# A change to a kernel

A Trainium2 kernel in Tile for eight cores. Each change is traced through the code before it is run; then its result is given, and at the end why.

## The inputs

From the reference program:

~~~python
kernel_name = 'mk_adaln_d1_jaxref_r8_f70f1d'
~~~

The reference program's inputs, by name, type and shape, before any split over the cores:

~~~text
L0_attn_q: bfloat16 [16, 256, 128]
L0_attn_Wq: bfloat16 [128, 128]
L0_attn_bq: bfloat16 [128]
L0_attn_Wk: bfloat16 [128, 128]
L0_attn_bk: bfloat16 [128]
L0_attn_Wv: bfloat16 [128, 128]
L0_attn_bv: bfloat16 [128]
L0_attn_Wo: bfloat16 [128, 128]
L0_attn_bo: bfloat16 [128]
L0_attn_rel_table: bfloat16 [129, 8]
L0_ffn_rw1: bfloat16 [128, 512]
L0_ffn_rb1: bfloat16 [512]
L0_ffn_rw2: bfloat16 [512, 8]
L0_ffn_rb2: bfloat16 [8]
L0_ffn_w1: bfloat16 [8, 128, 512]
L0_ffn_b1: bfloat16 [8, 512]
L0_ffn_w2: bfloat16 [8, 512, 128]
L0_ffn_b2: bfloat16 [8, 128]
L0_c: bfloat16 [16, 128]
L0_wmod: bfloat16 [128, 768]
~~~

## The kernel

This version passes the check below.

~~~python
import numpy as np
import ml_dtypes
import concourse.bass as bass
from concourse import mybir
AF = mybir.ActivationFunctionType
OP = mybir.AluOpType
F32 = mybir.dt.float32
BF = mybir.dt.bfloat16
CORES = ("core_a", "core_b", "hbm")
EPS = 1e-5
def input_shard_spec():
    return {"L0_attn_q": (CORES, None, None), "L0_c": (CORES, None)}
def _consts():
    p = np.arange(128)
    ident = np.eye(128, dtype=np.float32)
    maskq = (p[:, None] // 8 == np.arange(16)[None, :]).astype(np.float32)
    maskb = np.repeat(maskq, 32, axis=1)
    expand = np.zeros((128, 16, 8, 4), np.float32)
    for h in range(16):
        for d in range(8):
            expand[h * 8 + d, h, d, :] = 1.0
    maskr = (3 - (p[:, None] % 4) == np.arange(4)[None, :]).astype(np.float32)
    allc = np.concatenate([ident, expand.reshape(128, 512), maskr, maskb], axis=1)
    return allc.astype(ml_dtypes.bfloat16)
def kernel(tc, ins, outs):
    nc = tc.nc
    x, c = ins["L0_attn_q"], ins["L0_c"]
    cb_np = _consts()
    NCB = cb_np.shape[1]
    cb_d = nc.inline_tensor(cb_np, name="const_bf")
    sync, act, pool, dve, pe = nc.sync, nc.scalar, nc.gpsimd, nc.vector, nc.tensor
    ISQ = float(1.0 / np.sqrt(8.0))
    with tc.sbuf_pool(name="sb", bufs=1) as sb, tc.sbuf_pool(name="wk", bufs=2) as wk, \
            tc.psum_pool(name="psS", bufs=3) as psS, tc.psum_pool(name="psM", bufs=2) as psM, \
            tc.tile_pool(name="dr", bufs=1, space=bass.MemoryType.DRAM) as dr:
        def S_(name):
            return psS.tile([128, 1024], F32, name=name, tag="S")
        def M_(name, dt=F32, cols=512):
            return psM.tile([128, cols], dt, name=name, tag="M")
        def T_(name, shape, dt=F32):
            return sb.tile(shape, dt, name=name)
        act.preload_act_table_set("natural_log_exp_and_others")
        xt = T_("xt", [128, 2, 2, 128], BF)
        sync.dma_start(out=xt[:], in_=x[:, :, :].rearrange("b (p t) e -> p b t e", t=2))
        cT_in = T_("cT_in", [128, 2], BF)
        bqkv = T_("bqkv", [128, 3], BF)
        relT = T_("relT", [8, 129], BF)
        cb = T_("cb", [128, NCB], BF)
        wmod = T_("wmod", [128, 768], BF)
        wq, wkk, wv, wo = (T_(n, [128, 128], BF) for n in ("wq", "wkk", "wv", "wo"))
        with nc.allow_non_contiguous_dma(reason="small transposed tables"):
            act.dma_start(out=relT[:], in_=ins["L0_attn_rel_table"][:, :].rearrange("r d -> d r"))
            act.dma_start(out=cT_in[:], in_=c[:, :].rearrange("b e -> e b"))
            sync.dma_start(out=wmod[:], in_=ins["L0_wmod"][:, :])
            act.dma_start(out=cb[:], in_=cb_d[:, :])
            for i, n in enumerate(("bq", "bk", "bv")):
                sync.dma_start(out=bqkv[:, i:i + 1], in_=ins["L0_attn_" + n][:].rearrange("(e o) -> e o", o=1))
        for t, n in ((wq, "Wq"), (wkk, "Wk"), (wv, "Wv"), (wo, "Wo")):
            sync.dma_start(out=t[:], in_=ins["L0_attn_" + n][:, :])
        bo_row = T_("bo_row", [1, 128], BF)
        sync.dma_start(out=bo_row[:], in_=ins["L0_attn_bo"][:].rearrange("(o e) -> o e", o=1))
        b1x = T_("b1x", [128, 9, 128], BF)
        for cc in range(4):
            sync.dma_start(out=b1x[32 * cc:32 * cc + 1, 0:8, :],
                           in_=ins["L0_ffn_b1"][:, 128 * cc:128 * cc + 128].rearrange("(o k) f -> o k f", o=1))
            sync.dma_start(out=b1x[32 * cc:32 * cc + 1, 8, :],
                           in_=ins["L0_ffn_rb1"][128 * cc:128 * cc + 128].rearrange("(o f) -> o f", o=1))
        b2 = T_("b2", [8, 128], BF)
        sync.dma_start(out=b2[:], in_=ins["L0_ffn_b2"][:, :])
        rb2 = T_("rb2", [1, 8], BF)
        sync.dma_start(out=rb2[:], in_=ins["L0_ffn_rb2"][:].rearrange("(o e) -> o e", o=1))
        rw1 = T_("rw1", [128, 512], BF)
        sync.dma_start(out=rw1[:], in_=ins["L0_ffn_rw1"][:, :])
        rw2 = T_("rw2", [128, 4, 8], BF)
        sync.dma_start(out=rw2[:], in_=ins["L0_ffn_rw2"][:, :].rearrange("(c p) e -> p c e", p=128))
        w1 = T_("w1", [128, 8, 512], BF)
        w2 = T_("w2", [128, 8, 4, 128], BF)
        for e in range(0, 8, 2):
            sync.dma_start(out=w1[:, e:e + 2, :], in_=ins["L0_ffn_w1"][e:e + 2, :, :].rearrange("k e f -> e k f"))
            sync.dma_start(out=w2[:, e:e + 2], in_=ins["L0_ffn_w2"][e:e + 2, :, :].rearrange("k (c p) f -> p k c f", p=128))
        ident = cb[:, 0:128]
        expand = cb[:, 128:640].rearrange("p (h r) -> p h r", h=16)
        maskr = cb[:, 640:644]
        maskb = cb[:, 644:1156].rearrange("p (h n) -> p h n", h=16)
        epsT = T_("epsT", [128, 1])
        dve.memset(epsT[:], EPS)
        ones = T_("ones", [128, 512], BF)
        pool.memset(ones[:], 1.0)
        vA = T_("vA", [128, 4, 16, 9], BF)
        pool.memset(vA[:], 1.0)
        zz = T_("zz", [8, 192], BF)
        pool.memset(zz[:], 0.0)
        rext = T_("rext", [8, 512], BF)
        relF = T_("relF", [8, 2])
        act.activation(relF[:, 0:1], relT[:, 0:1], AF.Copy)
        act.activation(relF[:, 1:2], relT[:, 128:129], AF.Copy)
        act.activation(rext[:, 191:320], relT[:, :], AF.Copy)
        act.activation(rext[:, 0:191], zz[:, 0:191], AF.Identity, bias=relF[:, 0:1])
        act.activation(rext[:, 320:512], zz[:], AF.Identity, bias=relF[:, 1:2])
        rext_d = dr.tile([8, 512], BF, name="rext_d")
        act.dma_start(out=rext_d[:], in_=rext[:])
        MW = 496
        Mt = T_("Mt", [128, MW], BF)
        src = rext_d[:]
        for g in range(4):
            sk = bass.AP(tensor=src.tensor, offset=src.offset + 4 * g, ap=[[512, 8], [1, 4], [1, MW]])
            (act if g % 2 else sync).dma_start(out=Mt[32 * g:32 * g + 32, :], in_=sk)
        def ln_stats(src, n, name):
            st = T_(name + "_st", [128, n, 6])
            mv = T_(name + "_mv", [128, n, 2])
            for t in range(n):
                dve.bn_stats(st[:, t], src[:, t])
            for t in range(n):
                dve.bn_aggr(mv[:, t], st[:, t])
            rs = T_(name + "_rs", [128, n])
            act.activation(rs[:], mv[:, :, 1], AF.Ln, bias=epsT[:])
            act.activation(rs[:], rs[:], AF.Exp, scale=-0.5)
            return mv, rs
        xf = xt[:].rearrange("p b t e -> p (b t) e")
        mv1, rs1 = ln_stats(xf, 4, "ln1")
        xn = T_("xn", [128, 4, 128], BF)
        for t in range(4):
            dve.tensor_scalar(xn[:, t], xf[:, t], mv1[:, t, 0:1], rs1[:, t:t + 1], op0=OP.subtract, op1=OP.mult)
        sg = T_("sg", [128, 2])
        act.activation(sg[:], cT_in[:], AF.Exp, scale=-1.0)
        dve.tensor_scalar(sg[:], sg[:], 1.0, None, op0=OP.add)
        dve.reciprocal(sg[:], sg[:])
        sc = T_("sc", [128, 2], BF)
        dve.tensor_tensor(sc[:], sg[:], cT_in[:], op=OP.mult)
        pm = M_("pm")
        for i, k in enumerate((0, 1, 3, 4)):
            pe.matmul(pm[:, 2 * i:2 * i + 2], lhsT=wmod[:, 128 * k:128 * k + 128], rhs=sc[:], start=True, stop=True)
        modc = T_("modc", [128, 4, 2])
        dve.tensor_copy(modc[:], pm[:, 0:8].rearrange("p (k b) -> p k b", k=4))
        dve.tensor_scalar(modc[:, 1::2], modc[:, 1::2], 1.0, None, op0=OP.add)
        bqF = T_("bqF", [128, 3])
        dve.tensor_copy(bqF[:], bqkv[:])
        bkc = T_("bkc", [128, 1])
        dve.tensor_scalar(bkc[:], bqF[:, 1:2], ISQ, None, op0=OP.mult)
        pT = M_("pT", BF, 1024)
        for t in range(4):
            pe.transpose(pT[:, t * 128:(t + 1) * 128], xn[:, t], ident)
        hT = T_("hT", [128, 512], BF)
        for b in range(2):
            dve.tensor_scalar(hT[:, 256 * b:256 * b + 256].rearrange("e (p t) -> e t p", t=2),
                              pT[:, 256 * b:256 * b + 256].rearrange("e (t p) -> e t p", t=2),
                              modc[:, 1, b:b + 1], modc[:, 0, b:b + 1], op0=OP.mult, op1=OP.add)
        pq = M_("pq")
        pe.matmul(pq[:], lhsT=wq[:], rhs=hT[:], start=True, stop=True)
        qT = T_("qT", [128, 4, 4, 32], BF)
        pqv = pq[:].rearrange("p (k a q c) -> p k q a c", k=4, a=8, q=4)
        for g in range(4):
            o, i_ = qT[:, :, g].rearrange("p k (a c) -> p k a c", c=4), pqv[:, :, 3 - g]
            if g % 2 == 0:
                dve.tensor_scalar(o, i_, bqF[:, 0:1], None, op0=OP.add)
            else:
                act.activation(o, i_, AF.Identity, bias=bqF[:, 0:1])
        pk = M_("pk")
        pe.matmul(pk[:], lhsT=wkk[:], rhs=hT[:], start=True, stop=True)
        kT = T_("kT", [128, 512], BF)
        act.activation(kT[:], pk[:], AF.Identity, bias=bkc[:], scale=ISQ)
        qB = T_("qB", [128, 4, 4, 16, 32], BF)
        def mask_q(k):
            dve.tensor_tensor(qB[:, k], qT[:, k].unsqueeze(2).to_broadcast([128, 4, 16, 32]),
                              maskb.unsqueeze(1).to_broadcast([128, 4, 16, 32]), op=OP.mult)
        qR = T_("qR", [128, 16, 32, 4], BF)
        mask_q(0)
        for hh in range(2):
            pr = S_("pr")
            for h8 in range(8):
                for g in range(4):
                    pe.matmul(pr[32 * g:32 * g + 32, h8 * 128:(h8 + 1) * 128], lhsT=expand[:, hh * 8 + h8, :],
                              rhs=qT[:, :, g], start=True, stop=True, tile_position=(0, 32 * g))
            for j in range(2):
                dve.tensor_tensor(
                    qR[:, hh * 8 + 4 * j:hh * 8 + 4 * j + 4].rearrange("p h n c -> p (h n) c"),
                    pr[:, 512 * j:512 * j + 512].rearrange("p (n c) -> p n c", c=4),
                    maskr.unsqueeze(1).to_broadcast([128, 128, 4]), op=OP.mult)
        pvv = M_("pvv")
        for i in range(4):
            pe.matmul(pvv[:, i * 128:(i + 1) * 128], lhsT=hT[:, i * 128:(i + 1) * 128], rhs=wv[:], start=True, stop=True)
        dve.tensor_copy(vA[:, :, :, 0:8], pvv[:].rearrange("p (i h d) -> p i h d", i=4, h=16))
        for k in range(1, 4):
            mask_q(k)
        cT = T_("cT", [128, 512], BF)
        eTs = {}
        def unit(k, jh, gp):
            b, ah = k // 2, k % 2
            if (jh, gp) == (0, 0):
                eTs[k] = wk.tile([128, 2, 16, 4, 32], BF, name="eT")
            sp = S_("sp")
            for j in range(2):
                pe.matmul(sp[:, 512 * j:512 * j + 512], lhsT=kT[:, b * 256 + jh * 128:b * 256 + jh * 128 + 128],
                          rhs=qB[:, k, gp * 2 + j].rearrange("p h n -> p (h n)"), start=True, stop=False)
            for a in range(8):
                t0 = jh * 128 - 16 * (8 * ah + a) + 240
                for j in range(2):
                    g = gp * 2 + j
                    ov = sp[:, 512 * j:512 * j + 512].rearrange("p (h a c) -> p h a c", h=16, a=8)
                    pe.matmul(ov[:, :, a, :], lhsT=Mt[32 * g:32 * g + 32, t0:t0 + 128],
                              rhs=qR[32 * g:32 * g + 32, :, k * 8 + a, :],
                              start=False, stop=(a == 7), tile_position=(32 * g, 0))
            act.activation(eTs[k][:, jh, :, 2 * gp:2 * gp + 2, :].rearrange("p h g n -> p g h n"),
                           sp[:].rearrange("p (g h n) -> p g h n", g=2, h=16), AF.Exp)
        def context(k):
            b, eT = k // 2, eTs[k]
            pc = M_("pc")
            for h in range(16):
                for jh in range(2):
                    pe.matmul(pc[:, 9 * h:9 * h + 9], lhsT=eT[:, jh, h].rearrange("p g n -> p (g n)"),
                              rhs=vA[:, 2 * b + jh, h, :], start=(jh == 0), stop=(jh == 1))
            pcv = pc[:, 0:144].rearrange("p (h k) -> p h k", k=9)
            rc = wk.tile([128, 16], F32, name="rc")
            dve.reciprocal(rc[:], pcv[:, :, 8])
            cn = wk.tile([128, 16, 8], BF, name="cn")
            dve.tensor_tensor(cn[:], pcv[:, :, 0:8], rc[:].unsqueeze(2).to_broadcast([128, 16, 8]), op=OP.mult)
            pct = M_("pct", BF, 1024)
            pe.transpose(pct[:, 0:128], cn[:].rearrange("p h d -> p (h d)"), ident)
            cTv = cT[:, k * 128:k * 128 + 128].rearrange("p (a q c) -> p q a c", a=8, q=4)
            pcs = pct[:, 0:128].rearrange("p (g a c) -> p g a c", g=4, a=8)
            for g in range(4):
                dve.tensor_scalar(cTv[:, 3 - g], pcs[:, g], bqF[:, 2:3], None, op0=OP.add)
        gate = T_("gate", [128, 2, 2, 128])
        wog = T_("wog", [128, 2, 128], BF)
        bog = T_("bog", [1, 2, 128], BF)
        rgb = T_("rgb", [128, 2, 128])
        def gates():
            scr = T_("scr", [128, 2, 128], BF)
            pool.tensor_copy(scr[:], sc[:].unsqueeze(2).to_broadcast([128, 2, 128]))
            pg = M_("pg")
            for b in range(2):
                for i, k in enumerate((2, 5)):
                    pe.matmul(pg[:, (i * 2 + b) * 128:(i * 2 + b + 1) * 128], lhsT=scr[:, b, :],
                              rhs=wmod[:, 128 * k:128 * k + 128], start=True, stop=True)
            graw, gs, gneg = T_("graw", [128, 512]), T_("gs", [128, 512]), T_("gneg", [128, 512])
            dve.tensor_copy(graw[:], pg[:])
            dve.tensor_scalar(gs[:], graw[:], 0.0, 2.0, op0=OP.is_ge, op1=OP.mult)
            dve.tensor_scalar(gs[:], gs[:], -1.0, None, op0=OP.add)
            dve.tensor_scalar(gneg[:], graw[:], -1.0, 0.25, op0=OP.mult, op1=OP.max)
            pool.tensor_tensor(gneg[:], gneg[:], graw[:], op=OP.max) if False else \
                dve.tensor_tensor(gneg[:], gneg[:], graw[:], op=OP.max)
            pool.tensor_tensor(gate[:].rearrange("p a b e -> p (a b e)"), gs[:], gneg[:], op=OP.mult)
            for b in range(2):
                pool.tensor_tensor(wog[:, b], wo[:], gate[:, 0, b], op=OP.mult)
                pool.tensor_tensor(bog[:, b], bo_row[:], gate[0:1, 0, b], op=OP.mult)
            dve.reciprocal(rgb[:, 0], gate[:, 1, 0])
            dve.reciprocal(rgb[:, 1], gate[:, 1, 1])
        x1 = T_("x1", [128, 4, 128])
        h2 = T_("h2", [128, 512], BF)
        rs2 = {}
        def middle(b):
            pa = M_("pa")
            for t in range(2):
                o = pa[:, t * 128:(t + 1) * 128]
                pe.matmul(o, lhsT=cT[:, 256 * b:256 * b + 256].rearrange("p (n t) -> p t n", t=2)[:, t],
                          rhs=wog[:, b], start=True, stop=False)
                pe.matmul(o, lhsT=ones[0:1, 0:128], rhs=bog[:, b], start=False, stop=True)
            x1b = x1[:, 2 * b:2 * b + 2]
            dve.tensor_tensor(x1b, pa[:, 0:256].rearrange("p (t e) -> p t e", t=2), xt[:, b], op=OP.add)
            mv, rs = ln_stats(x1b, 2, "ln2_%d" % b)
            rs2[b] = rs
            x2 = T_("x2_%d" % b, [128, 2, 128], BF)
            for t in range(2):
                dve.tensor_scalar(x2[:, t], x1b[:, t], mv[:, t, 0:1], rs[:, t:t + 1], op0=OP.subtract, op1=OP.mult)
            pT2 = M_("pT2", BF, 1024)
            for t in range(2):
                pe.transpose(pT2[:, t * 128:(t + 1) * 128], x2[:, t], ident)
            dve.tensor_scalar(h2[:, 256 * b:256 * b + 256], pT2[:, 0:256],
                              modc[:, 3, b:b + 1], modc[:, 2, b:b + 1], op0=OP.mult, op1=OP.add)
        units = [(jh, gp) for jh in range(2) for gp in range(2)]
        for k in range(4):
            for i, (jh, gp) in enumerate(units):
                unit(k, jh, gp)
                if i == 1 and k > 0:
                    context(k - 1)
                    if k == 2:
                        middle(0)
            if k == 0:
                gates()
        context(3)
        middle(1)
        warm = T_("warm", [128, 1])
        act.activation(warm[:], rs2[1][:, 0:1], AF.Silu)
        def hidden(wsrc, e):
            sh = wk.tile([128, 4, 512], BF, name="sh", tag="sh")
            phs = [S_("ph"), S_("ph")]
            for cc in range(4):
                o = phs[cc // 2][:, 512 * (cc % 2):512 * (cc % 2) + 512]
                pe.matmul(o, lhsT=b1x[32 * cc:32 * cc + 1, e, :], rhs=ones[32 * cc:32 * cc + 1, :], start=True, stop=False,
                          tile_position=(32 * cc, 0))
            for cc in range(4):
                o = phs[cc // 2][:, 512 * (cc % 2):512 * (cc % 2) + 512]
                pe.matmul(o, lhsT=wsrc[:, 128 * cc:128 * cc + 128], rhs=h2[:], start=False, stop=True)
            for c2 in range(2):
                act.activation(sh[:, 2 * c2:2 * c2 + 2].rearrange("p c n -> p (c n)"), phs[c2][:], AF.Silu)
            return sh
        we = T_("we", [128, 4, 8])
        acc = T_("acc", [128, 4, 128])
        def router(sr):
            pl = M_("pl")
            for t in range(4):
                for cc in range(4):
                    pe.matmul(pl[:, 8 * t:8 * t + 8], lhsT=sr[:, cc, 128 * t:128 * t + 128], rhs=rw2[:, cc, :],
                              start=(cc == 0), stop=False)
                pe.matmul(pl[:, 8 * t:8 * t + 8], lhsT=ones[0:1, 0:128], rhs=rb2[:], start=False, stop=True)
            lg, mx = T_("lg", [128, 4, 8]), T_("mx", [128, 4, 8])
            dve.tensor_copy(lg[:].rearrange("p t e -> p (t e)"), pl[:, 0:32])
            for t in range(4):
                dve.max(mx[:, t], lg[:, t])
            dd, p1, p2, w_b = (T_(n, [128, 4, k]) for n, k in (("dd", 1), ("p1", 1), ("p2", 1), ("w_b", 8)))
            dve.tensor_tensor(dd[:], mx[:, :, 1:2], mx[:, :, 0:1], op=OP.subtract)
            act.activation(p2[:], dd[:], AF.Tanh, scale=0.5)
            dve.tensor_scalar(p1[:], p2[:], -0.5, 0.5, op0=OP.mult, op1=OP.add)
            dve.tensor_scalar(p2[:], p2[:], 0.5, 0.5, op0=OP.mult, op1=OP.add)
            dve.tensor_tensor(we[:], lg[:], mx[:, :, 0:1].to_broadcast([128, 4, 8]), op=OP.is_ge)
            dve.tensor_tensor(w_b[:], lg[:], mx[:, :, 1:2].to_broadcast([128, 4, 8]), op=OP.is_ge)
            dve.tensor_tensor(w_b[:], w_b[:], we[:], op=OP.subtract)
            dve.tensor_tensor(we[:], we[:], p1[:].to_broadcast([128, 4, 8]), op=OP.mult)
            dve.tensor_tensor(w_b[:], w_b[:], p2[:].to_broadcast([128, 4, 8]), op=OP.mult)
            dve.tensor_tensor(we[:], we[:], w_b[:], op=OP.add)
            web = T_("web", [128, 4, 8], BF)
            dve.tensor_copy(web[:], we[:])
            pw = M_("pw", BF, 1024)
            for t in range(4):
                pe.transpose(pw[0:8, 128 * t:128 * t + 128], web[:, t], ident)
            weT = T_("weT", [8, 512], BF)
            dve.tensor_copy(weT[:], pw[0:8, 0:512])
            pB = M_("pB")
            for t in range(4):
                pe.matmul(pB[:, 128 * t:128 * t + 128], lhsT=weT[:, 128 * t:128 * t + 128], rhs=b2[:], start=True, stop=True)
            for b in range(2):
                pool.tensor_tensor(acc[:, 2 * b:2 * b + 2], x1[:, 2 * b:2 * b + 2],
                                   rgb[:, b].unsqueeze(1).to_broadcast([128, 2, 128]), op=OP.mult)
            dve.tensor_tensor(acc[:].rearrange("p t e -> p (t e)"), acc[:].rearrange("p t e -> p (t e)"), pB[:], op=OP.add)
        mine = T_("mine", [128, 4, 128], BF)
        def second(sh, e):
            py = M_("py")
            for t in range(4):
                for cc in range(4):
                    pe.matmul(py[:, 128 * t:128 * t + 128], lhsT=sh[:, cc, 128 * t:128 * t + 128],
                              rhs=w2[:, e, cc], start=(cc == 0), stop=(cc == 3))
            for t in range(4):
                dve.scalar_tensor_tensor(acc[:, t], py[:, 128 * t:128 * t + 128], we[:, t, e:e + 1], acc[:, t],
                                         op0=OP.mult, op1=OP.add)
                if e == 7 and t % 2 == 1:
                    b = t // 2
                    dve.tensor_tensor(mine[:, 2 * b:2 * b + 2], acc[:, 2 * b:2 * b + 2],
                                      gate[:, 1, b].unsqueeze(1).to_broadcast([128, 2, 128]), op=OP.mult)
        sr = hidden(rw1[:], 8)
        prev = hidden(w1[:, 0], 0)
        router(sr)
        for e in range(1, 8):
            cur = hidden(w1[:, e], e)
            second(prev, e - 1)
            prev = cur
        second(prev, 7)
        every = T_("every", [128, 8, 512], BF)
        with tc.collective(replica_groups=[list(range(8))], shared_outs=[every[:]], sems=1) as cc_:
            (recv,) = cc_.sems
            inc = cc_.remote_dma_broadcast_einops(every[:], mine[:].rearrange("p t e -> p (t e)"), remote_sem=recv,
                                                  repeat="R p f -> S p R f")
            cc_.wait_inc(recv, inc, acquire=[every[:]])
        for b in range(2):
            sync.dma_start(out=outs[0][:, :, :].rearrange("(r b) (p t) e -> b p r (t e)", b=2, t=2)[b],
                           in_=every[:, :, 256 * b:256 * b + 256])
~~~

## The check

Each version is built for the chip and then run in the instruction-level simulator with its race detector on. The run must end, and the outputs must be finite and agree with the reference within bounds. A version can fail by a data race, a semaphore race, a deadlock, NaN or inf, wrong values, a read of memory that it has not written, or a refusal by the build. The simulator fills memory that was never written with NaN and refuses most reads of bytes that still belong to an earlier tile. Tile gives a tile its slot at its first write; tiles of one tag take their slots in the order in which the code first writes them, while other ready work may be reordered; a deadlock over slots is found when the kernel is built.

## Change 1, to the kernel above

~~~diff
--- before.py
+++ after.py
@@ -49,14 +49,28 @@
         wmod = T_("wmod", [128, 768], BF)
         wq, wkk, wv, wo = (T_(n, [128, 128], BF) for n in ("wq", "wkk", "wv", "wo"))
         with nc.allow_non_contiguous_dma(reason="small transposed tables"):
+            act.dma_start(out=cT_in[:], in_=c[:, :].rearrange("b e -> e b"))
             act.dma_start(out=relT[:], in_=ins["L0_attn_rel_table"][:, :].rearrange("r d -> d r"))
-            act.dma_start(out=cT_in[:], in_=c[:, :].rearrange("b e -> e b"))
             sync.dma_start(out=wmod[:], in_=ins["L0_wmod"][:, :])
             act.dma_start(out=cb[:], in_=cb_d[:, :])
+            sync.dma_start(out=wq[:], in_=ins["L0_attn_Wq"][:, :])
+            sync.dma_start(out=wkk[:], in_=ins["L0_attn_Wk"][:, :])
             for i, n in enumerate(("bq", "bk", "bv")):
                 sync.dma_start(out=bqkv[:, i:i + 1], in_=ins["L0_attn_" + n][:].rearrange("(e o) -> e o", o=1))
-        for t, n in ((wq, "Wq"), (wkk, "Wk"), (wv, "Wv"), (wo, "Wo")):
-            sync.dma_start(out=t[:], in_=ins["L0_attn_" + n][:, :])
+        sync.dma_start(out=wv[:], in_=ins["L0_attn_Wv"][:, :])
+        sync.dma_start(out=wo[:], in_=ins["L0_attn_Wo"][:, :])
+        rext = T_("rext", [8, 512], BF)
+        pool.tensor_copy(rext[:, 191:320], relT[:, :])
+        pool.tensor_copy(rext[:, 0:191], relT[:, 0:1].to_broadcast([8, 191]))
+        pool.tensor_copy(rext[:, 320:512], relT[:, 128:129].to_broadcast([8, 192]))
+        rext_d = dr.tile([8, 512], BF, name="rext_d")
+        sync.dma_start(out=rext_d[:], in_=rext[:])
+        MW = 496
+        Mt = T_("Mt", [128, MW], BF)
+        src = rext_d[:]
+        for g in range(4):
+            sk = bass.AP(tensor=src.tensor, offset=src.offset + 4 * g, ap=[[512, 8], [1, 4], [1, MW]])
+            sync.dma_start(out=Mt[32 * g:32 * g + 32, :], in_=sk)
         bo_row = T_("bo_row", [1, 128], BF)
         sync.dma_start(out=bo_row[:], in_=ins["L0_attn_bo"][:].rearrange("(o e) -> o e", o=1))
         b1x = T_("b1x", [128, 9, 128], BF)
@@ -88,45 +102,36 @@
         pool.memset(ones[:], 1.0)
         vA = T_("vA", [128, 4, 16, 9], BF)
         pool.memset(vA[:], 1.0)
-        zz = T_("zz", [8, 192], BF)
-        pool.memset(zz[:], 0.0)
-        rext = T_("rext", [8, 512], BF)
-        relF = T_("relF", [8, 2])
-        act.activation(relF[:, 0:1], relT[:, 0:1], AF.Copy)
-        act.activation(relF[:, 1:2], relT[:, 128:129], AF.Copy)
-        act.activation(rext[:, 191:320], relT[:, :], AF.Copy)
-        act.activation(rext[:, 0:191], zz[:, 0:191], AF.Identity, bias=relF[:, 0:1])
-        act.activation(rext[:, 320:512], zz[:], AF.Identity, bias=relF[:, 1:2])
-        rext_d = dr.tile([8, 512], BF, name="rext_d")
-        act.dma_start(out=rext_d[:], in_=rext[:])
-        MW = 496
-        Mt = T_("Mt", [128, MW], BF)
-        src = rext_d[:]
-        for g in range(4):
-            sk = bass.AP(tensor=src.tensor, offset=src.offset + 4 * g, ap=[[512, 8], [1, 4], [1, MW]])
-            (act if g % 2 else sync).dma_start(out=Mt[32 * g:32 * g + 32, :], in_=sk)
-        def ln_stats(src, n, name):
-            st = T_(name + "_st", [128, n, 6])
-            mv = T_(name + "_mv", [128, n, 2])
-            for t in range(n):
+        nhalf = T_("nhalf", [128, 2])
+        pool.memset(nhalf[:], -0.5)
+        def ln(src, name, on_pool):
+            st, mv, rs = T_(name + "_st", [128, 2, 6]), T_(name + "_mv", [128, 2, 2]), T_(name + "_rs", [128, 2])
+            for t in range(2):
                 dve.bn_stats(st[:, t], src[:, t])
-            for t in range(n):
+            for t in range(2):
                 dve.bn_aggr(mv[:, t], st[:, t])
-            rs = T_(name + "_rs", [128, n])
-            act.activation(rs[:], mv[:, :, 1], AF.Ln, bias=epsT[:])
-            act.activation(rs[:], rs[:], AF.Exp, scale=-0.5)
-            return mv, rs
-        xf = xt[:].rearrange("p b t e -> p (b t) e")
-        mv1, rs1 = ln_stats(xf, 4, "ln1")
-        xn = T_("xn", [128, 4, 128], BF)
-        for t in range(4):
-            dve.tensor_scalar(xn[:, t], xf[:, t], mv1[:, t, 0:1], rs1[:, t:t + 1], op0=OP.subtract, op1=OP.mult)
+            if on_pool:
+                dve.tensor_scalar(rs[:], mv[:, :, 1], EPS, None, op0=OP.add)
+                pool.tensor_tensor(rs[:], rs[:], nhalf[:], op=OP.pow)
+            else:
+                act.activation(rs[:], mv[:, :, 1], AF.Ln, bias=epsT[:])
+                act.activation(rs[:], rs[:], AF.Exp, scale=-0.5)
+            xn = T_(name + "_xn", [128, 2, 128], BF)
+            for t in range(2):
+                dve.tensor_scalar(xn[:, t], src[:, t], mv[:, t, 0:1], rs[:, t:t + 1], op0=OP.subtract, op1=OP.mult)
+            return xn
+        def burn(n, lhsT, rhs, cols):
+            wm = S_("wm")
+            for i in range(n):
+                pe.matmul(wm[:, 0:cols], lhsT=lhsT, rhs=rhs, start=True, stop=True)
+        burn(5, xt[:, 0, 0], xt[:].rearrange("p b t e -> p (b t e)"), 512)
         sg = T_("sg", [128, 2])
         act.activation(sg[:], cT_in[:], AF.Exp, scale=-1.0)
         dve.tensor_scalar(sg[:], sg[:], 1.0, None, op0=OP.add)
         dve.reciprocal(sg[:], sg[:])
         sc = T_("sc", [128, 2], BF)
         dve.tensor_tensor(sc[:], sg[:], cT_in[:], op=OP.mult)
+        xn0 = ln(xt[:, 0], "ln1_0", False)
         pm = M_("pm")
         for i, k in enumerate((0, 1, 3, 4)):
             pe.matmul(pm[:, 2 * i:2 * i + 2], lhsT=wmod[:, 128 * k:128 * k + 128], rhs=sc[:], start=True, stop=True)
@@ -134,54 +139,71 @@
         dve.tensor_copy(modc[:], pm[:, 0:8].rearrange("p (k b) -> p k b", k=4))
         dve.tensor_scalar(modc[:, 1::2], modc[:, 1::2], 1.0, None, op0=OP.add)
         bqF = T_("bqF", [128, 3])
-        dve.tensor_copy(bqF[:], bqkv[:])
+        pool.tensor_copy(bqF[:], bqkv[:])
         bkc = T_("bkc", [128, 1])
-        dve.tensor_scalar(bkc[:], bqF[:, 1:2], ISQ, None, op0=OP.mult)
-        pT = M_("pT", BF, 1024)
-        for t in range(4):
-            pe.transpose(pT[:, t * 128:(t + 1) * 128], xn[:, t], ident)
+        pool.tensor_scalar(bkc[:], bqF[:, 1:2], ISQ, None, op0=OP.mult)
+        maskrF = T_("maskrF", [128, 4])
+        pool.tensor_copy(maskrF[:], maskr)
         hT = T_("hT", [128, 512], BF)
-        for b in range(2):
-            dve.tensor_scalar(hT[:, 256 * b:256 * b + 256].rearrange("e (p t) -> e t p", t=2),
-                              pT[:, 256 * b:256 * b + 256].rearrange("e (t p) -> e t p", t=2),
+        qT = T_("qT", [128, 4, 4, 32], BF)
+        kT = T_("kT", [128, 512], BF)
+        def project(b, xn, both):
+            pT = M_("pT", BF, 1024)
+            for t in range(2):
+                pe.transpose(pT[:, t * 128:(t + 1) * 128], xn[:, t], ident)
+            if both:
+                burn(2, xn[:, 0], ones[:], 512)
+            hb = hT[:, 256 * b:256 * b + 256]
+            dve.tensor_scalar(hb.rearrange("e (p t) -> e t p", t=2), pT[:, 0:256].rearrange("e (t p) -> e t p", t=2),
                               modc[:, 1, b:b + 1], modc[:, 0, b:b + 1], op0=OP.mult, op1=OP.add)
-        pq = M_("pq")
-        pe.matmul(pq[:], lhsT=wq[:], rhs=hT[:], start=True, stop=True)
-        qT = T_("qT", [128, 4, 4, 32], BF)
-        pqv = pq[:].rearrange("p (k a q c) -> p k q a c", k=4, a=8, q=4)
-        for g in range(4):
-            o, i_ = qT[:, :, g].rearrange("p k (a c) -> p k a c", c=4), pqv[:, :, 3 - g]
-            if g % 2 == 0:
-                dve.tensor_scalar(o, i_, bqF[:, 0:1], None, op0=OP.add)
+            pqk = M_("pqk")
+            pe.matmul(pqk[:, 0:256], lhsT=wq[:], rhs=hb, start=True, stop=True)
+            pe.matmul(pqk[:, 256:512], lhsT=wkk[:], rhs=hb, start=True, stop=True)
+            if both:
+                burn(4, wq[:], hb, 256)
+            pqv = pqk[:, 0:256].rearrange("p (k a q c) -> p k q a c", k=2, a=8, q=4)
+            for g in range(4):
+                o, i_ = qT[:, 2 * b:2 * b + 2, g].rearrange("p k (a c) -> p k a c", c=4), pqv[:, :, 3 - g]
+                if both and g % 2:
+                    act.activation(o, i_, AF.Identity, bias=bqF[:, 0:1])
+                else:
+                    dve.tensor_scalar(o, i_, bqF[:, 0:1], None, op0=OP.add)
+            if both:
+                act.activation(kT[:, 256 * b:256 * b + 256], pqk[:, 256:512], AF.Identity, bias=bkc[:], scale=ISQ)
             else:
-                act.activation(o, i_, AF.Identity, bias=bqF[:, 0:1])
-        pk = M_("pk")
-        pe.matmul(pk[:], lhsT=wkk[:], rhs=hT[:], start=True, stop=True)
-        kT = T_("kT", [128, 512], BF)
-        act.activation(kT[:], pk[:], AF.Identity, bias=bkc[:], scale=ISQ)
+                dve.tensor_scalar(kT[:, 256 * b:256 * b + 256], pqk[:, 256:512], ISQ, bkc[:], op0=OP.mult, op1=OP.add)
         qB = T_("qB", [128, 4, 4, 16, 32], BF)
-        def mask_q(k):
-            dve.tensor_tensor(qB[:, k], qT[:, k].unsqueeze(2).to_broadcast([128, 4, 16, 32]),
-                              maskb.unsqueeze(1).to_broadcast([128, 4, 16, 32]), op=OP.mult)
+        def mask_q(k, gp):
+            dve.tensor_tensor(qB[:, k, 2 * gp:2 * gp + 2], qT[:, k, 2 * gp:2 * gp + 2].unsqueeze(2).to_broadcast([128, 2, 16, 32]),
+                              maskb.unsqueeze(1).to_broadcast([128, 2, 16, 32]), op=OP.mult)
         qR = T_("qR", [128, 16, 32, 4], BF)
-        mask_q(0)
-        for hh in range(2):
+        def rel_q(b, both):
             pr = S_("pr")
-            for h8 in range(8):
+            for h in range(16):
                 for g in range(4):
-                    pe.matmul(pr[32 * g:32 * g + 32, h8 * 128:(h8 + 1) * 128], lhsT=expand[:, hh * 8 + h8, :],
-                              rhs=qT[:, :, g], start=True, stop=True, tile_position=(0, 32 * g))
-            for j in range(2):
-                dve.tensor_tensor(
-                    qR[:, hh * 8 + 4 * j:hh * 8 + 4 * j + 4].rearrange("p h n c -> p (h n) c"),
-                    pr[:, 512 * j:512 * j + 512].rearrange("p (n c) -> p n c", c=4),
-                    maskr.unsqueeze(1).to_broadcast([128, 128, 4]), op=OP.mult)
-        pvv = M_("pvv")
-        for i in range(4):
-            pe.matmul(pvv[:, i * 128:(i + 1) * 128], lhsT=hT[:, i * 128:(i + 1) * 128], rhs=wv[:], start=True, stop=True)
-        dve.tensor_copy(vA[:, :, :, 0:8], pvv[:].rearrange("p (i h d) -> p i h d", i=4, h=16))
-        for k in range(1, 4):
-            mask_q(k)
+                    pe.matmul(pr[32 * g:32 * g + 32, h * 64:h * 64 + 64], lhsT=expand[:, h, :],
+                              rhs=qT[:, 2 * b:2 * b + 2, g], start=True, stop=True, tile_position=(0, 32 * g))
+            if both:
+                burn(4, wq[:], qT[:, 0:2].rearrange("p k g n -> p (k g n)"), 256)
+            prv = pr[:].rearrange("p (h n c) -> p h n c", h=16, c=4)
+            qv = qR[:, :, 16 * b:16 * b + 16, :]
+            if both:
+                for c4 in range(4):
+                    act.activation(qv[:, 8:16, :, c4], prv[:, 8:16, :, c4], AF.Copy, scale=maskrF[:, c4:c4 + 1])
+            for i in range(1 if both else 2):
+                dve.tensor_tensor(qv[:, 8 * i:8 * i + 8], prv[:, 8 * i:8 * i + 8],
+                                  maskr.unsqueeze(1).unsqueeze(1).to_broadcast([128, 8, 16, 4]), op=OP.mult)
+        def values(b):
+            pvv = M_("pvv")
+            for i in range(2):
+                pe.matmul(pvv[:, i * 128:(i + 1) * 128], lhsT=hT[:, b * 256 + i * 128:b * 256 + (i + 1) * 128],
+                          rhs=wv[:], start=True, stop=True)
+            dve.tensor_copy(vA[:, 2 * b:2 * b + 2, :, 0:8], pvv[:, 0:256].rearrange("p (i h d) -> p i h d", i=2, h=16))
+        project(0, xn0, True)
+        rel_q(0, True)
+        mask_q(0, 0)
+        mask_q(0, 1)
+        values(0)
         cT = T_("cT", [128, 512], BF)
         eTs = {}
         def unit(k, jh, gp):
@@ -237,8 +259,7 @@
             dve.tensor_scalar(gs[:], graw[:], 0.0, 2.0, op0=OP.is_ge, op1=OP.mult)
             dve.tensor_scalar(gs[:], gs[:], -1.0, None, op0=OP.add)
             dve.tensor_scalar(gneg[:], graw[:], -1.0, 0.25, op0=OP.mult, op1=OP.max)
-            pool.tensor_tensor(gneg[:], gneg[:], graw[:], op=OP.max) if False else \
-                dve.tensor_tensor(gneg[:], gneg[:], graw[:], op=OP.max)
+            pool.tensor_tensor(gneg[:], gneg[:], graw[:], op=OP.max)
             pool.tensor_tensor(gate[:].rearrange("p a b e -> p (a b e)"), gs[:], gneg[:], op=OP.mult)
             for b in range(2):
                 pool.tensor_tensor(wog[:, b], wo[:], gate[:, 0, b], op=OP.mult)
@@ -257,109 +278,120 @@
                 pe.matmul(o, lhsT=ones[0:1, 0:128], rhs=bog[:, b], start=False, stop=True)
             x1b = x1[:, 2 * b:2 * b + 2]
             dve.tensor_tensor(x1b, pa[:, 0:256].rearrange("p (t e) -> p t e", t=2), xt[:, b], op=OP.add)
-            mv, rs = ln_stats(x1b, 2, "ln2_%d" % b)
-            rs2[b] = rs
-            x2 = T_("x2_%d" % b, [128, 2, 128], BF)
-            for t in range(2):
-                dve.tensor_scalar(x2[:, t], x1b[:, t], mv[:, t, 0:1], rs[:, t:t + 1], op0=OP.subtract, op1=OP.mult)
+            x2 = ln(x1b, "ln2_%d" % b, True)
+            rs2[b] = x2
             pT2 = M_("pT2", BF, 1024)
             for t in range(2):
                 pe.transpose(pT2[:, t * 128:(t + 1) * 128], x2[:, t], ident)
             dve.tensor_scalar(h2[:, 256 * b:256 * b + 256], pT2[:, 0:256],
                               modc[:, 3, b:b + 1], modc[:, 2, b:b + 1], op0=OP.mult, op1=OP.add)
         units = [(jh, gp) for jh in range(2) for gp in range(2)]
+        fill = {
+            (0, 0): lambda: (mask_q(1, 0), mask_q(1, 1)),
+            (0, 3): lambda: project(1, ln(xt[:, 1], "ln1_1", False), False),
+            (1, 1): lambda: (context(0), rel_q(1, False)),
+            (1, 2): lambda: (mask_q(2, 0), mask_q(2, 1), values(1)),
+            (1, 3): gates,
+            (2, 1): lambda: (context(1), mask_q(3, 0), mask_q(3, 1)),
+            (2, 2): lambda: middle(0),
+            (3, 1): lambda: context(2),
+        }
         for k in range(4):
             for i, (jh, gp) in enumerate(units):
                 unit(k, jh, gp)
-                if i == 1 and k > 0:
-                    context(k - 1)
-                    if k == 2:
-                        middle(0)
-            if k == 0:
-                gates()
+                if (k, i) in fill:
+                    fill[k, i]()
         context(3)
-        middle(1)
         warm = T_("warm", [128, 1])
-        act.activation(warm[:], rs2[1][:, 0:1], AF.Silu)
-        def hidden(wsrc, e):
-            sh = wk.tile([128, 4, 512], BF, name="sh", tag="sh")
-            phs = [S_("ph"), S_("ph")]
+        act.activation(warm[:], eTs[3][:, 1, 15, 3, 31:32], AF.Silu)
+        def hidden(wsrc, e, b):
+            sh = wk.tile([128, 4, 256], BF, name="sh", tag="sh", bufs=3)
+            ph = S_("ph")
+            hb = h2[:, 256 * b:256 * b + 256]
+            for cc in (0, 2, 1, 3):
+                pe.matmul(ph[:, 256 * cc:256 * cc + 256], lhsT=b1x[32 * cc:32 * cc + 1, e, :], rhs=ones[32 * cc:32 * cc + 1, 0:256],
+                          start=(cc % 2 == 0), stop=False, tile_position=(32 * cc, 0))
             for cc in range(4):
-                o = phs[cc // 2][:, 512 * (cc % 2):512 * (cc % 2) + 512]
-                pe.matmul(o, lhsT=b1x[32 * cc:32 * cc + 1, e, :], rhs=ones[32 * cc:32 * cc + 1, :], start=True, stop=False,
-                          tile_position=(32 * cc, 0))
-            for cc in range(4):
-                o = phs[cc // 2][:, 512 * (cc % 2):512 * (cc % 2) + 512]
-                pe.matmul(o, lhsT=wsrc[:, 128 * cc:128 * cc + 128], rhs=h2[:], start=False, stop=True)
-            for c2 in range(2):
-                act.activation(sh[:, 2 * c2:2 * c2 + 2].rearrange("p c n -> p (c n)"), phs[c2][:], AF.Silu)
+                pe.matmul(ph[:, 256 * cc:256 * cc + 256], lhsT=wsrc[:, 128 * cc:128 * cc + 128], rhs=hb,
+                          start=False, stop=(cc % 2 == 1))
+            act.activation(sh[:].rearrange("p c n -> p (c n)"), ph[:], AF.Silu)
             return sh
         we = T_("we", [128, 4, 8])
         acc = T_("acc", [128, 4, 128])
-        def router(sr):
+        def router(sr, b):
             pl = M_("pl")
-            for t in range(4):
+            for t in range(2):
                 for cc in range(4):
                     pe.matmul(pl[:, 8 * t:8 * t + 8], lhsT=sr[:, cc, 128 * t:128 * t + 128], rhs=rw2[:, cc, :],
                               start=(cc == 0), stop=False)
                 pe.matmul(pl[:, 8 * t:8 * t + 8], lhsT=ones[0:1, 0:128], rhs=rb2[:], start=False, stop=True)
-            lg, mx = T_("lg", [128, 4, 8]), T_("mx", [128, 4, 8])
-            dve.tensor_copy(lg[:].rearrange("p t e -> p (t e)"), pl[:, 0:32])
-            for t in range(4):
+            nm = "_%d" % b
+            lg, mx = T_("lg" + nm, [128, 2, 8]), T_("mx" + nm, [128, 2, 8])
+            dve.tensor_copy(lg[:].rearrange("p t e -> p (t e)"), pl[:, 0:16])
+            for t in range(2):
                 dve.max(mx[:, t], lg[:, t])
-            dd, p1, p2, w_b = (T_(n, [128, 4, k]) for n, k in (("dd", 1), ("p1", 1), ("p2", 1), ("w_b", 8)))
+            dd, p1, p2, w_b = (T_(n + nm, [128, 2, k]) for n, k in (("dd", 1), ("p1", 1), ("p2", 1), ("w_b", 8)))
+            web_ = we[:, 2 * b:2 * b + 2]
             dve.tensor_tensor(dd[:], mx[:, :, 1:2], mx[:, :, 0:1], op=OP.subtract)
             act.activation(p2[:], dd[:], AF.Tanh, scale=0.5)
+            dve.tensor_tensor(web_, lg[:], mx[:, :, 0:1].to_broadcast([128, 2, 8]), op=OP.is_ge)
+            dve.tensor_tensor(w_b[:], lg[:], mx[:, :, 1:2].to_broadcast([128, 2, 8]), op=OP.is_ge)
+            dve.tensor_tensor(w_b[:], w_b[:], web_, op=OP.subtract)
             dve.tensor_scalar(p1[:], p2[:], -0.5, 0.5, op0=OP.mult, op1=OP.add)
             dve.tensor_scalar(p2[:], p2[:], 0.5, 0.5, op0=OP.mult, op1=OP.add)
-            dve.tensor_tensor(we[:], lg[:], mx[:, :, 0:1].to_broadcast([128, 4, 8]), op=OP.is_ge)
-            dve.tensor_tensor(w_b[:], lg[:], mx[:, :, 1:2].to_broadcast([128, 4, 8]), op=OP.is_ge)
-            dve.tensor_tensor(w_b[:], w_b[:], we[:], op=OP.subtract)
-            dve.tensor_tensor(we[:], we[:], p1[:].to_broadcast([128, 4, 8]), op=OP.mult)
-            dve.tensor_tensor(w_b[:], w_b[:], p2[:].to_broadcast([128, 4, 8]), op=OP.mult)
-            dve.tensor_tensor(we[:], we[:], w_b[:], op=OP.add)
-            web = T_("web", [128, 4, 8], BF)
-            dve.tensor_copy(web[:], we[:])
+            dve.tensor_tensor(web_, web_, p1[:].to_broadcast([128, 2, 8]), op=OP.mult)
+            dve.tensor_tensor(w_b[:], w_b[:], p2[:].to_broadcast([128, 2, 8]), op=OP.mult)
+            dve.tensor_tensor(web_, web_, w_b[:], op=OP.add)
+            web = T_("web" + nm, [128, 2, 8], BF)
+            dve.tensor_copy(web[:], web_)
             pw = M_("pw", BF, 1024)
-            for t in range(4):
+            for t in range(2):
                 pe.transpose(pw[0:8, 128 * t:128 * t + 128], web[:, t], ident)
-            weT = T_("weT", [8, 512], BF)
-            dve.tensor_copy(weT[:], pw[0:8, 0:512])
+            weT = T_("weT" + nm, [8, 256], BF)
+            dve.tensor_copy(weT[:], pw[0:8, 0:256])
             pB = M_("pB")
-            for t in range(4):
+            for t in range(2):
                 pe.matmul(pB[:, 128 * t:128 * t + 128], lhsT=weT[:, 128 * t:128 * t + 128], rhs=b2[:], start=True, stop=True)
-            for b in range(2):
-                pool.tensor_tensor(acc[:, 2 * b:2 * b + 2], x1[:, 2 * b:2 * b + 2],
-                                   rgb[:, b].unsqueeze(1).to_broadcast([128, 2, 128]), op=OP.mult)
-            dve.tensor_tensor(acc[:].rearrange("p t e -> p (t e)"), acc[:].rearrange("p t e -> p (t e)"), pB[:], op=OP.add)
-        mine = T_("mine", [128, 4, 128], BF)
-        def second(sh, e):
+            ab = acc[:, 2 * b:2 * b + 2]
+            pool.tensor_tensor(ab, x1[:, 2 * b:2 * b + 2], rgb[:, b].unsqueeze(1).to_broadcast([128, 2, 128]), op=OP.mult)
+            dve.tensor_tensor(ab, ab, pB[:, 0:256].rearrange("p (t e) -> p t e", t=2), op=OP.add)
+        mine = [T_("mine%d" % b, [128, 2, 128], BF) for b in range(2)]
+        def second(sh, e, b):
             py = M_("py")
-            for t in range(4):
+            for t in range(2):
                 for cc in range(4):
                     pe.matmul(py[:, 128 * t:128 * t + 128], lhsT=sh[:, cc, 128 * t:128 * t + 128],
                               rhs=w2[:, e, cc], start=(cc == 0), stop=(cc == 3))
-            for t in range(4):
-                dve.scalar_tensor_tensor(acc[:, t], py[:, 128 * t:128 * t + 128], we[:, t, e:e + 1], acc[:, t],
+            for t in range(2):
+                T = 2 * b + t
+                dve.scalar_tensor_tensor(acc[:, T], py[:, 128 * t:128 * t + 128], we[:, T, e:e + 1], acc[:, T],
                                          op0=OP.mult, op1=OP.add)
-                if e == 7 and t % 2 == 1:
-                    b = t // 2
-                    dve.tensor_tensor(mine[:, 2 * b:2 * b + 2], acc[:, 2 * b:2 * b + 2],
-                                      gate[:, 1, b].unsqueeze(1).to_broadcast([128, 2, 128]), op=OP.mult)
-        sr = hidden(rw1[:], 8)
-        prev = hidden(w1[:, 0], 0)
-        router(sr)
-        for e in range(1, 8):
-            cur = hidden(w1[:, e], e)
-            second(prev, e - 1)
+            if e == 7:
+                dve.tensor_tensor(mine[b][:], acc[:, 2 * b:2 * b + 2],
+                                  gate[:, 1, b].unsqueeze(1).to_broadcast([128, 2, 128]), op=OP.mult)
+        def gather(b):
+            every = T_("every%d" % b, [128, 8, 256], BF)
+            with tc.collective(replica_groups=[list(range(8))], shared_outs=[every[:]], sems=1) as cc_:
+                (recv,) = cc_.sems
+                inc = cc_.remote_dma_broadcast_einops(every[:], mine[b][:].rearrange("p t e -> p (t e)"), remote_sem=recv,
+                                                      repeat="R p f -> S p R f")
+                cc_.wait_inc(recv, inc, acquire=[every[:]])
+            sync.dma_start(out=outs[0][:, :, :].rearrange("(r b) (p t) e -> b p r (t e)", b=2, t=2)[b], in_=every[:])
+        sr0 = hidden(rw1[:], 8, 0)
+        prev = (hidden(w1[:, 0], 0, 0), 0, 0)
+        router(sr0, 0)
+        middle(1)
+        items = [(e, 0) for e in range(1, 8)] + [("r", 1)] + [(e, 1) for e in range(8)]
+        sr1 = None
+        for e, b in items:
+            if e == "r":
+                sr1 = hidden(rw1[:], 8, 1)
+                continue
+            cur = (hidden(w1[:, e], e, b), e, b)
+            second(*prev)
+            if prev[1:] == (7, 0):
+                router(sr1, 1)
+                gather(0)
             prev = cur
-        second(prev, 7)
-        every = T_("every", [128, 8, 512], BF)
-        with tc.collective(replica_groups=[list(range(8))], shared_outs=[every[:]], sems=1) as cc_:
-            (recv,) = cc_.sems
-            inc = cc_.remote_dma_broadcast_einops(every[:], mine[:].rearrange("p t e -> p (t e)"), remote_sem=recv,
-                                                  repeat="R p f -> S p R f")
-            cc_.wait_inc(recv, inc, acquire=[every[:]])
-        for b in range(2):
-            sync.dma_start(out=outs[0][:, :, :].rearrange("(r b) (p t) e -> b p r (t e)", b=2, t=2)[b],
-                           in_=every[:, :, 256 * b:256 * b + 256])
+        second(*prev)
+        gather(1)
~~~

### Trace

1. Hunks in order.
 - Loads: `cT_in` goes first. `wq` and `wkk` move. `rext` is now built by `pool.tensor_copy`. `rext_d` and the four `Mt` loads all issue on `sync`.
 - `zz`, `relF` and `ln_stats` go. `nhalf`, `ln` (two tiles, optional Pool `pow`) and `burn` (tag S, no reader) come in.
 - `project`, `rel_q` and `values` work per batch half, `mask_q` per `k` and `gp`. `pq` and `pk` merge into one bank `pqk`, and `maskrF` is new.
 - `gates`: one max moves to Pool.
 - `middle` uses `ln(..., True)`, and the `fill` table schedules the pieces. `warm` reads `eTs[3]`.
 - `hidden(wsrc, e, b)`: one S tile `ph` instead of two, 256 columns per `cc`, `sh` with `bufs=3`. `router`, `second`, `mine` and `gather` work per half, with two collectives.

2. `rext`: the three copies cover 0:191, 191:320 and 320:512, all 512 columns of 8 partitions. Widths 191 + 129 + 192 = 512 match the broadcast shapes. Each `Mt` source row reads at most offset 12 + 3 + 495 = 510 within a 512 row. The `rext_d` load depends on a tracked DRAM tile, so Tile places the wait. No uninitialised byte is read.

3. New Pool operands: `relT`, `rext`, `bqkv`, `bqF`, `bkc`, `maskr`, `maskrF`, `rs`, `nhalf`, `gneg` and `graw` are all SBUF, so the ban on GpSimd touching PSUM is respected. For `pow` on Pool the Trainium skill does not say; nothing printed refuses it. `rs` holds variance + EPS, so `pow(-0.5)` equals the old Ln/Exp result.

4. `burn`: `wm[:, 0:cols]` with cols 512 or 256 stays in one bank. Operands are `xt` (loaded), `xn`, `ones`, `wq`, `hb` and `qT[:, 0:2]`, all written earlier in program order. Could an unread S tile hold its slot? Its only accessors are matmuls, so its release depends on those alone. PSUM is 3 × 2 + 2 × 1 = 8 banks, as before.

5. `project(0)`: `hb` is columns 0:256. The Q matmul fills `pqk[:, 0:256]` and K fills 256:512, each with start and stop. The second start clears bits in that bank but not data, and the Q group is already complete, so nothing is lost. `pqv` splits 256 = 2·8·4·4. `qT[:, 0:2, g]` gets k = 0, 1; `project(1)` gets k = 2, 3. ScalarE and DVE both read this bank, and Tile serialises same-bank accesses by two engines.

6. `rel_q(0)`: head h writes columns 64h to 64h+63. Heads 0..7 are bank 0 and 8..15 are bank 1. The four g values use column tiles (0, 32g), hence different quadrants. ACT covers heads 8..15 with the per-partition mask and DVE covers 0..7; `qv` is query blocks 0..15. For b=1, DVE runs i=0 and 1 into blocks 16..31. All of `qR` is written.

7. Does `fill` write each input before its unit? Unit k=1 needs blocks 8..15 and `qB[:, 1]`: blocks from `rel_q(0)`, `qB` at (0,0). Unit k=2 needs `project(1)` at (0,3), `rel_q(1)` at (1,1) and masks at (1,2): all earlier. Unit 3's masks come at (2,1). `context(2)` at (3,1) needs `values(1)`, done at (1,2). `middle(0)` at (2,2) needs `gates` at (1,3) and contexts 0 and 1: present. This ordering holds.

8. MoE order: `router(sr0, 0)` precedes the first `second`. The trip (0,1) does `hidden`, then `second` of (7,0), then `router(sr1, 1)` and `gather(0)`. `second` uses `we[:, 2:4]` only from the next trip on. Live `sh` tiles on that trip are h(7,0), `sr1` and h(0,1): three, which equals `bufs=3`, so no slot cycle. `middle(1)` comes before the first `hidden` with b=1. `mine0` and `mine1` are separate tiles, as are `every0` and `every1`, and each collective waits on its own `recv`. How semaphores are handed out is not printed.

9. `hidden`, flags: `ph` is 1024 fp32, two banks. Columns `256 * cc` put cc=0 and cc=1 in bank 0, cc=2 and cc=3 in bank 1. Bias order is 0, 2, 1, 3 with `start=(cc % 2 == 0)`. cc=0 clears bank 0's bits and writes 0:256; cc=1, without start, finds clear bits at 256:512 and overwrites. The four weight matmuls then add. Arithmetic is right.

10. `hidden`, timing: the same bias matmuls carry `tile_position=(32 * cc, 0)` with K=1 operands at partition 32cc. So cc=0 sits on row tile 0 and cc=1 on row tile 32, both writing all four quadrants of bank 0. cc=2 (row tile 64) and cc=3 (row tile 96) share bank 1. Before the change, `phs[cc // 2]` at `512 * (cc % 2)` gave each cc its own bank. Do cc=0 and cc=1 run apart because cc=2 stands between them? The Trainium skill's TensorE page gives about 4 ns between starts of different row tiles, while 256 columns stream for about 107 ns warm. One matmul between delays cc=1 by roughly 8 ns, so the two overlap.

11. Does anything order that pair? Both are TensorE instructions, so Tile leaves queue order only, and that is not enough across row tiles. In-order completion does not stop their writes overlapping. The skill's PSUM page says different row tiles may not access one bank at once, and records `PSUM_COLLISION` for such writes at four or more columns; here there are 256. The weight matmuls use all rows and come afterwards, so they do not separate the pair.

12. For contrast, `unit` puts row tile 32·(2gp+j) in bank j only. Its full-height `kT` matmul shares rows with the row tiles, so neither meets this hazard. The new defect is confined to `hidden`, and it occurs on the first call, `hidden(rw1[:], 8, 0)`, and on every later one.

13. Weighing: schedule, slots, shapes and accumulation flags close. The exposed access is bias cc=1 beside bias cc=0 in one PSUM bank from disjoint row tiles, with no order. The forecast is a PSUM bank conflict reported as a race. The remaining doubt is whether the race detector models row-tile overlap; if it does not, the numbers should come out right.

Verdict before the run: it fails with a data race (chance of passing: 36 in 100).

### Result

The version was refused by the build.

~~~text
AssertionError: tensor_tensor on nc.gpsimd: max with in0 dt.float32, in1 dt.float32 and out dt.float32 has no Pool-engine datapath: with a floating-point out the Pool engine runs only pow, or add, subtract and mult on floating-point inputs (neuron-cc: NCC_IBIR766 "the Pool engine only supports pow/add/subtract/mult for float TensorTensor", or NCC_IXCG966 / NCC_IXCG083 when in0 is a 32- or 64-bit integer); use nc.vector.tensor_tensor
~~~

## Trying a fix

The message names a tensor_tensor on nc.gpsimd with op max, in0, in1 and out all dt.float32. `pool` is `nc.gpsimd`, and the only Pool max in the code is `pool.tensor_tensor(gneg[:], gneg[:], graw[:], op=OP.max)` in `gates`; `gneg` and `graw` are default F32 tiles. The change set it off: the old expression's `if False` always took the `dve` branch, so this Pool line never ran. By the message, Pool's float tensor_tensor has only pow, add, subtract and mult. Step 3 checked memory placement and pow, not this op. A repair must keep the max on an engine that has it, so VectorE takes it. The other Pool tensor_tensor calls are pow in `ln` and mult in `gates` and `router`, all on the allowed list; no second place needs mending.

~~~diff
--- before.py
+++ after.py
@@ -260,5 +260,5 @@
             dve.tensor_scalar(gs[:], gs[:], -1.0, None, op0=OP.add)
             dve.tensor_scalar(gneg[:], graw[:], -1.0, 0.25, op0=OP.mult, op1=OP.max)
-            pool.tensor_tensor(gneg[:], gneg[:], graw[:], op=OP.max)
+            dve.tensor_tensor(gneg[:], gneg[:], graw[:], op=OP.max)
             pool.tensor_tensor(gate[:].rearrange("p a b e -> p (a b e)"), gs[:], gneg[:], op=OP.mult)
             for b in range(2):
~~~

VectorE already ran this max in the passing version, with the same tiles and types, so the refusal should go; no tile or byte is added. The risk is a second fault behind it: in `hidden`, the bias matmuls of row tiles 0 and 32 write one PSUM bank, and those of 64 and 96 another, with queue order only. The build stopped before the race detector could judge that, so the chance is near even. Chance of passing: 48 in 100.

The patched version failed with a data race.

~~~text
concourse.bass_interp.WorkerRaceCondition: Worker process crashed during simulation: 1 (exit code 1), 2 (exit code 1), 3 (exit code 1), 4 (exit code 1), 5 (exit code 1), 6 (exit code 1), 7 (exit code 1), 8 (exit code 1)
Worker 1 raised bass_rust.PsumBankConflict: PSUM bank conflict (core 0): PE WRITE(ph_978) and the earlier PE WRITE(ph_978) both use PSUM bank 0, partitions 0-31, and nothing orders them: the earlier instruction is PE instruction #1116 and engine PE is only synchronized with PE instructions through #1076. PSUM collision: two Tensor Engine matmuls from different row tiles (stationary operands at SBUF partitions 0 and 32, tiling mode 32x128) write the same PSUM bank quadrant (partitions 0-127 and 0-127) without ordering. The PE array runs different row tiles of one tiling mode concurrently; on tr [cut]
[cut]
~~~

### A second try, on top of the first

The first fault is gone; the race that it hid, found in steps 10 and 11, now shows. The message, cut after "on tr", names two PE writes to `ph_978`, PSUM bank 0, from operands at SBUF partitions 0 and 32. PE #1116 is the earlier write; PE is synchronized only through #1076. In `hidden`, `256 * cc` puts cc=0 and cc=1 in one bank, while `32 * cc` and `tile_position` give them row tiles 0 and 32. Row tiles 64 and 96 share the other bank. The change's single `ph` set this off. A repair must use one row tile per bank: `cc // 2` chooses it, and a new `b1x` axis holds the `cc % 2` row. Splitting `ph` would take four banks again. No other printed bank mixes row tiles this way.

~~~diff
--- before.py
+++ after.py
@@ -74,9 +74,10 @@
         bo_row = T_("bo_row", [1, 128], BF)
         sync.dma_start(out=bo_row[:], in_=ins["L0_attn_bo"][:].rearrange("(o e) -> o e", o=1))
-        b1x = T_("b1x", [128, 9, 128], BF)
+        b1x = T_("b1x", [128, 2, 9, 128], BF)
         for cc in range(4):
-            sync.dma_start(out=b1x[32 * cc:32 * cc + 1, 0:8, :],
+            r0 = 32 * (cc // 2)
+            sync.dma_start(out=b1x[r0:r0 + 1, cc % 2, 0:8, :],
                            in_=ins["L0_ffn_b1"][:, 128 * cc:128 * cc + 128].rearrange("(o k) f -> o k f", o=1))
-            sync.dma_start(out=b1x[32 * cc:32 * cc + 1, 8, :],
+            sync.dma_start(out=b1x[r0:r0 + 1, cc % 2, 8, :],
                            in_=ins["L0_ffn_rb1"][128 * cc:128 * cc + 128].rearrange("(o f) -> o f", o=1))
         b2 = T_("b2", [8, 128], BF)
@@ -310,6 +311,7 @@
             hb = h2[:, 256 * b:256 * b + 256]
             for cc in (0, 2, 1, 3):
-                pe.matmul(ph[:, 256 * cc:256 * cc + 256], lhsT=b1x[32 * cc:32 * cc + 1, e, :], rhs=ones[32 * cc:32 * cc + 1, 0:256],
-                          start=(cc % 2 == 0), stop=False, tile_position=(32 * cc, 0))
+                r0 = 32 * (cc // 2)
+                pe.matmul(ph[:, 256 * cc:256 * cc + 256], lhsT=b1x[r0:r0 + 1, cc % 2, e, :], rhs=ones[r0:r0 + 1, 0:256],
+                          start=(cc % 2 == 0), stop=False, tile_position=(r0, 0))
             for cc in range(4):
                 pe.matmul(ph[:, 256 * cc:256 * cc + 256], lhsT=wsrc[:, 128 * cc:128 * cc + 128], rhs=hb,
~~~

Bank 0 now receives its bias from row tile 0 alone and bank 1 from row tile 32 alone, so queue order suffices inside each bank. Flags, columns and bias values stay as step 9 found them. `b1x` grows from 2304 to 4608 bytes per partition, which SBUF should hold. The code after the first `hidden`, above all the two collectives, may not have been reached by the detector, and that is the remaining doubt. Chance of passing: 82 in 100.

The patched version passed the check.

The pass confirms both repairs: the build accepts the VectorE max, and the detector, which also saw the two collectives, finds no race. It was not run on a chip. The patch cures both faults and keeps the single `ph`, but gives up the overlap of cc=0 with cc=1 and of cc=2 with cc=3. "A repair must use one row tile per bank" is too strong: a semaphore wait between the two writes also orders them. The code shows no further place to mend.

## Why change 1 failed

For a `tensor_tensor` with a floating-point output, the builder accepts on the Pool engine only pow, or add, subtract and mult on floating-point inputs. The rule comes from the builder's assertion, which cites neuron-cc. What protected the line before was `if False`: the Pool form was never evaluated, and the max ran on VectorE.

The fault behind it has its own rule. Different row tiles of one tiling mode may not write one PSUM bank and quadrant at the same time, and TensorE queue order does not keep them apart, as the Trainium skill's PSUM page states. Before the change, `phs[cc // 2]` at `512 * (cc % 2)` gave each row tile a bank to itself.

On a chip. The build refuses this version, so no program exists and nothing reaches a chip.

The trace in hindsight. Step 3 is where the first fault was passed over. It checked `gneg` and `graw` only for memory ("all SBUF, so the ban on GpSimd touching PSUM is respected") and asked about an operation only for `pow`. The printed clue was the removed text: the Pool max stood behind `if False`, so the passing kernel had never built it.

Step 13 was false where it left the bias pair as the one exposed point. It forecast a data race, but the build refused the version before any race could be looked for. Steps 10 to 12 hold: the first try's run reported the race that they named, in `hidden`. Step 13's doubt is settled too, since the detector does model row tiles. The patched version passed once each bank took its bias rows from one row tile.

To carry over. When an elementwise instruction moves to the Pool engine, check its operation and dtypes against what the builder allows there (for a `tensor_tensor` with a float output: pow, or add, subtract and mult on float inputs), besides checking that its operands are in SBUF. An arm behind `if False` in a passing kernel has never been built, so it is no evidence that the instruction is legal. When tiles are packed into fewer PSUM banks, check also that no 32-partition quadrant of a bank takes writes from two row tiles of one tiling mode with nothing but queue order between them.
